# A change to a kernel

A Trainium2 kernel in raw Bass. Each change is traced through the code before it is run; then its result is given, and at the end why.

## The inputs

From the reference program:

~~~python
kernel_name = 'mk_gnn_resnorm_d2_gnn_r8_c1e341'
~~~

The reference program's inputs, by name, type and shape:

~~~text
x: float32 [6250, 256]
src: int32 [106250]
dst: int32 [106250]
edge_type_16: int32 [106250]
L0_gnn_relvectors: float32 [16, 256]
L0_gnn_w_ih: float32 [768, 256]
L0_gnn_w_hh: float32 [768, 256]
L0_gnn_b_ih: float32 [768]
L0_gnn_b_hh: float32 [768]
L1_gnn_W: float32 [256, 256]
~~~

## The kernel

This version passes the check below. Parts that the changes do not touch are left out, as marked.

~~~python
from contextlib import ExitStack
import concourse.bass as bass
from concourse import mybir
F32, BF16, F16, I32 = mybir.dt.float32, mybir.dt.bfloat16, mybir.dt.float16, mybir.dt.int32
ALU, ACT = mybir.AluOpType, mybir.ActivationFunctionType
AX_X = mybir.AxisListType.X
N, D, E, R = 6250, 256, 106250, 16
P = 128
NT = -(-N // P)
LAST = N - (NT - 1) * P
B = NT + 1
C = 832
# ... lines 13 to 17 left out
H = 8
NG = C // H
J = NG + NT - 1
S = 4
SC = 2 * H
KC = -(-C // P)
KROWS = [min(P, C - k * P) for k in range(KC)]
W0 = D + R
RS = W0 + R
FG = 7
U = 4
# ... lines 29 to 32 left out
CH = 4
G = C // CH
# ... lines 35 to 51 stand in the diff
W8 = 2 * U
# ... lines 53 to 59 stand in the diff
QUAD = SUB // CH * 4
LAST_ROOTS = ((44, 2), (46, 2), (48, 1))
LAST_NODES = {44: (40,), 45: (41,), 46: (42,), 47: (43, 44), 48: (45,), 49: (46, 47, 48)}
# ... lines 63 to 69 stand in the diff
class Count:
    def __init__(self, sem):
# ... lines 72 to 78 left out
        self.first, self.per = self.value(), per
# ... lines 80 to 83 left out
def build(nc, x, src, dst, etype, rel, w_ih, w_hh, b_ih, b_hh, w1, out, table0, gdram, xpd):
    ctx = ExitStack()
    with ctx:
        def sb(name, shape, dt=F32):
            return ctx.enter_context(nc.sbuf_tensor(name, shape, dt))
        def sem(name):
            return ctx.enter_context(nc.semaphore(name))
        ps = ctx.enter_context(nc.psum_tensor("ps", [P, 8, 512], F32))
        iota = sb("iota", [P, IO])
        iota_p = sb("iota_p", [P, CH])
        ones_16 = sb("ones_16", [P, P], F16)
        ident = sb("ident", [P, P])
        ones = sb("ones", [P, P])
        zero_bf = sb("zero_bf", [P, P], BF16)
        sums1 = sb("sums1", [P, B * D])
        taken = [0]
        def early(*shape, dt=F32):
# ... lines 101 to 103 left out
            words = size * (4 if dt in (F32, I32) else 2) // 4
            part = sums1[:, taken[0]:taken[0] + words]
            taken[0] += words
            assert taken[0] <= NT * D
            part = part if dt == F32 else part.bitcast(dt)
            if len(shape) == 2:
                part = part.rearrange("p (a b) -> p a b", a=shape[0])
            if len(shape) == 3:
                part = part.rearrange("p (a b c) -> p a b c", a=shape[0], b=shape[1])
# ... lines 113 to 123 left out
        begin_b = taken[0]
# ... lines 125 to 128 left out
        before = early(P)
# ... lines 130 to 134 left out
        def again(first, last):
            at = [first]
            def part(*shape, dt=F32):
                size = 1
                for d in shape:
                    size *= d
                words = size * (4 if dt in (F32, I32) else 2) // 4
                view = sums1[:, at[0]:at[0] + words]
                at[0] += words
                assert at[0] <= last, (at[0], last)
                view = view if dt == F32 else view.bitcast(dt)
                if len(shape) == 2:
                    view = view.rearrange("p (a b) -> p a b", a=shape[0])
                if len(shape) == 3:
                    view = view.rearrange("p (a b c) -> p a b c", a=shape[0], b=shape[1])
                return view
            return part
        wnat = again(end_a - 2 * C, end_a)(2 * G3 // P // 2, D), again(begin_b, begin_b + SUB * P)(2 * G3 // P // 2 + 2, D)
        first = again(begin_b + SUB * P, end_b)
# ... lines 154 to 158 left out
        wide = again(end_a, end_a + KC * P)(KC, P)
        second = again(0, 3 * C)
        degc = second(2, SUB // 2 * B)
        tot = second(CH, SUB // CH, B)
        base1 = second(CH, SUB // CH, B)
        third = again(3 * C, 4 * C)
# ... lines 165 to 176 stand in the diff
        def perm_set(hots, buckets):
            return hots(PB, P, dt=F16), buckets(PB, G, dt=F16), hots(PB, P, dt=F16), hots(PB, P, dt=F16)
        free = again(begin_b, begin_b + SUB * P)
# ... lines 180 to 184 left out
        beside = again(end_a, end_b)
# ... lines 186 to 189 left out
        beside = again(begin_b, end_b)
        gate = beside(2, 2 * D)
        yc, g_out, tA = beside(U, D), beside(2, D), beside(2, D)
        beside = again(end_b, end_b + 2 * W0 + D)
# ... lines 194 to 199 left out
        m16 = sb("m16", [P, C], F16)
        n16 = sb("n16", [P, C], F16)
# ... lines 202 to 205 left out
        col1 = sb("col1", [P, 3, CH])
        upto1 = sb("upto1", [P, CH])
# ... lines 208 to 213 stand in the diff
        plain = KC * P
        dst_c, next_c, src_c, typ_c = (
            rows[:, a * plain:(a + 1) * plain].bitcast(I32).rearrange("p (k s) -> p k s", k=KC) for a in range(4))
        chunk = rows[:, 4 * plain:6 * plain].rearrange("p (k s w) -> p k s w", k=KC, w=2)
        pay0 = rows[:, 6 * plain:6 * plain + 2 * C].rearrange("p (c w) -> p c w", w=2)
# ... lines 219 to 230 stand in the diff
        onehot = sb("onehot", [P, U, H, P])
        sums0 = sb("sums0", [P, B * W0])
        planes = onehot[:, :, :, :].rearrange("p u k v -> p (u k v)")
# ... lines 234 to 241 left out
        def late(*shape, dt=F32):
# ... lines 243 to 245 left out
            words = size * (4 if dt in (F32, I32) else 2) // 4
# ... lines 247 to 253 left out
        perm1 = perm_buffers(late)
        scratch1 = late(2 * G)
# ... lines 256 to 276 left out
        s_slot = [sem(f"s_slot_{k}") for k in range(SC)]
        s_deg_oh, s_deg_mm, s_own = sem("s_deg_oh"), sem("s_deg_mm"), per_layer("s_own")
        s_before, s_degc, s_tot, s_seen = sem("s_before"), sem("s_degc"), sem("s_tot"), sem("s_seen")
        s_o2, s_run, s_prod, s_part = sem("s_o2"), sem("s_run"), sem("s_prod"), sem("s_part")
        s_pm, s_pv, s_pp, s_ext = sem("s_pm"), sem("s_pv"), sem("s_pp"), sem("s_ext")
        s_node_rd = sem("s_node_rd")
        s_marks, s_marks_mm = sem("s_marks"), sem("s_marks_mm")
        s_grp, s_free = map(per_layer, ("s_grp", "s_free"))
        s_upto, s_upto_mm = sem("s_upto"), sem("s_upto_mm")
        s_chunk, s_past, s_plan_mm, s_plan_rd = sem("s_chunk"), sem("s_past"), sem("s_plan_mm"), sem("s_plan_rd")
        s_exp = sem("s_exp")
        s_rows = [sem(f"s_rows{k}") for k in range(S * H)]
        s_ids, s_oh, s_mm, s_acc = map(per_layer, ("s_ids", "s_oh", "s_mm", "s_acc"))
# ... lines 290 to 296 left out
        s_y, s_ve, s_yc, s_ct, s_ycT = (sem(n) for n in ("s_y", "s_ve", "s_yc", "s_ct", "s_ycT"))
        s_whole = sem("s_whole")
# ... lines 299 to 304 stand in the diff
            return t // U if t < LAST_ROOTS[0][0] else next(
                LAST_ROOTS[0][0] // U + k for k, (a, n) in enumerate(LAST_ROOTS) if a <= t < a + n)
# ... lines 307 to 314 left out
        def whole_chunks(engine, t, a, first, done):
            engine.dma_start(t[:, 0:KC - 1, :], a[first:first + (KC - 1) * P * P].rearrange("(k p s) -> p k s", p=P, s=P)
                             ).then_inc(done, 16)
        def last_chunk(engine, t, a, first, done):
            r, at = FULL - (KC - 1) * P, (KC - 1) * P * P + first
            engine.dma_start(t[0:r, KC - 1, :], a[at:at + r * P].rearrange("(p s) -> p s", s=P)).then_inc(done, 16)
            engine.dma_start(t[r:r + 1, KC - 1, 0:REST - first], a[FULL * P + first:E].rearrange("(p s) -> p s", p=1)
                             ).then_inc(done, 16)
        block = ctx.enter_context(nc.Block())
        @block.sync
        def _(sp):
            whole_chunks(sp, dst_c, dst, 0, s_dst_in)
            whole_chunks(sp, next_c, dst, 1, s_dst_in)
            sp.wait_ge(s_pad, 4)
            last_chunk(sp, dst_c, dst, 0, s_dst_in)
            last_chunk(sp, next_c, dst, 1, s_dst_in)
            for a, w in enumerate((w_ih, w_hh)):
                sp.dma_start(wnat[a][:, 0:G3 // P], w.rearrange("(k p) d -> p k d", p=P)).then_inc(s_w, 16)
            sp.dma_start(wnat[1][:, G3 // P:G3 // P + 2], w1.rearrange("(k p) d -> p k d", p=P)).then_inc(s_w, 16)
            sp.dma_start(rel_s[:, :], rel).then_inc(s_w, 16)
            for a, b in enumerate((b_ih, b_hh)):
                sp.dma_start(brow[a], b.rearrange("(a n) -> a n", a=1)).then_inc(s_w, 16)
# ... lines 337 to 341 left out
            def arrived(n, i, s, h):
                for k in range(h):
                    sp.wait_ge(s_rows[s * h + k], i * 16 + (n * NG // S * 16 + 16))
                sp.sem_inc(s_grp[n], 1)
            def groups(n, table, count, ring, h, steps):
                arrived(n, 0, 0, h)
                arrived(n, 0, 1, h)
                sp.wait_ge(s_plan_rd, n + 1)
                for i in range(count // ring - 1):
                    for s in range(ring):
                        done = sp.value_load(table[0:1, bass.ds(i * ring + s, 1)], min_val=1, max_val=steps)
                        sp.wait_ge(s_mm[n], done)
                        sp.sem_inc(s_free[n], 1)
                        arrived(n, i + (s + 2) // ring, (s + 2) % ring, h)
                for s in range(2, ring):
                    arrived(n, count // ring - 1, s, h)
# ... lines 358 to 362 left out
            sp.wait_ge(s_pp, NB + 2)
            for k in range(2):
                sp.wait_ge(s_gst[k], (OWN_A + 1 - k) // 2 * 16)
            own_rows(0, OWN_A // 2, P)
            own_rows(OWN_A // 2, OWN_A - OWN_A // 2, P)
            for k in range(2):
                sp.wait_ge(s_gst[k], (NT + 1 - k) // 2 * 16)
            sp.wait_ge(s_x1, NT)
            sp.wait_ge(s_sums0, 2)
# ... lines 372 to 378 stand in the diff
                             ).then_inc(s_ost, 16)
            for a, tiles in PUTS:
                sp.wait_ge(s_o, a + tiles)
                put(a, tiles, P)
            sp.wait_ge(s_od, NT - ROOTS[-1])
            put(ROOTS[-1], NT - 1 - ROOTS[-1], P)
            put(NT - 1, 1, LAST)
            sp.wait_ge(s_ost, (len(PUTS) + 2) * 16)
        @block.gpsimd
        def _(pool):
# ... lines 389 to 391 left out
            Q.memset(tidx[:, C:C + S * H], 0).then_inc(s_ones, 1)
            Q.memset(ones[:, :], 1.0).then_inc(s_ones, 1)
# ... lines 394 to 484 left out
        def _(dve):
# ... lines 486 to 488 left out
            def note(ins):
                order[0].add(ins)
            def settle():
                dve.wait_ge(order[0].sem, order[0].value())
            def step(ins):
                note(ins)
                settle()
# ... lines 496 to 499 left out
            def floor_of(out_ap, in_ap, unit):
                rounded(out_ap, in_ap, -(unit - 1) / 2, 1.0 / unit)
# ... lines 502 to 604 left out
            def one_hot(out_ap, keys, count, width):
                return V.tensor_tensor(
                    out_ap, ps[:, 6, 0:width].rearrange("p (a v) -> p a v", a=1).to_broadcast([P, count, width]),
                    keys.rearrange("p (k a) -> p k a", a=1).to_broadcast([P, count, width]), ALU.is_equal)
            def hots(j, h, tiles, load=None):
# ... lines 610 to 616 left out
                dest = dve.value_load(steps_v[0][0:1, bass.ds(j * 5 + 4, 1)], min_val=0,
                                      max_val=((S - 1) * H) * RS + W0)
# ... lines 619 to 630 left out
            def evict(j, h, at):
                dve.wait_ge(s_mm[0], j + 1)
                dve.wait_ge(s_acc[0], j + 2)
                dest = sums0[:, bass.ds(at, W0)]
                V.tensor_tensor(dest, dest, ps[:, h, 0:W0], ALU.add).then_inc(s_acc[0], 1)
            def walk(first, last, task=None):
                if first == 0:
                    dve.sem_inc(s_acc[0], 2)
                    for j in range(2):
                        hots(j, j, tiles_of(j))
                tiles = tiles_of(first + 2)
                for j in range(first, last):
                    if task:
                        task(j)
                    at = hots(j + 2, (j + 2) % U, tiles, lambda: sums_at(j))
                    if j < last - 1:
# ... lines 647 to 691 stand in the diff
                V.scalar_tensor_tensor(xp[:, k, 2 * D:G3], ps[:, 2, 0:D], 0.5, bias[:, 3 * D:4 * D],
                                       ALU.mult, ALU.add).then_inc(s_xpv, 1)
# ... lines 694 to 738 left out
            def places(r, h):
# ... lines 740 to 744 left out
                dve.wait_ge(s_part, r * (SUB // 2) + SUB // 2)
                V.tensor_tensor(prod, hots, ps[:, 4:6, 0:SUB // 2 * B], ALU.mult).then_inc(s_prod, 1)
# ... lines 747 to 751 left out
            def split_places(k):
# ... lines 753 to 755 left out
                dve.wait_ge(s_part, (k * 4 + 5) * (SUB // 2))
# ... lines 757 to 759 left out
                step(V.scalar_tensor_tensor(cells(m16[:, :]), cells(n16[:, :]), -float(P), cells(pos),
                                            ALU.mult, ALU.add))
            def chunk_columns():
                for g in range(1, CH):
# ... lines 764 to 772 stand in the diff
                    note(V.tensor_tensor_scan(cum[:, g, :], g1[:, g, :], z1[:, g, :], 0.0, ALU.add, ALU.add))
                settle()
                step(V.tensor_tensor(off, g1, cum, ALU.subtract))
# ... lines 776 to 778 left out
                diagonal = ident[0:NT, 0:NT].rearrange("p (a b) -> p a b", a=1).to_broadcast([NT, CH, NT])
                for c, r in enumerate((cum, dif, e1)):
# ... lines 781 to 787 stand in the diff
                floor_of(n_end[0:NT, :], col1[0:NT, 2, :], P)
                step(V.scalar_tensor_tensor(m_end[0:NT, :], n_end[0:NT, :], -float(P), col1[0:NT, 2, :],
                                            ALU.mult, ALU.add))
                for g in range(CH):
# ... lines 792 to 819 stand in the diff
                dve.wait_ge(s_pp, q + 1)
# ... lines 821 to 835 stand in the diff
                    dve.wait_ge(s_marks_mm, g)
                note(V.tensor_scalar(marks_n[0:NT, 0, :], iota[0:NT, 0:G], n_end[0:NT, g:g + 1], None, ALU.is_gt))
                note(V.tensor_scalar(marks_n[0:NT, 1, :], iota[0:NT, 0:G], n_end[0:NT, g:g + 1], None, ALU.is_equal))
                step(V.tensor_scalar(marks_m[0:NT, :], iota[0:NT, 0:P], m_end[0:NT, g:g + 1], None, ALU.is_ge))
                dve.sem_inc(s_marks, 1)
            def extract(g, scratch):
                part = slice(g * G, (g + 1) * G)
                hb, lo = scratch[:, 0:G], scratch[:, G:2 * G]
                dve.wait_ge(s_pp, (g + 1) * NB + 2)
                dve.wait_ge(s_marks_mm, g + 1)
                bank = 2 if g else 0
                step(V.tensor_scalar(hb, ps[:, 7, G:2 * G], -(P - 1) / 2, 1.0 / P, ALU.add, ALU.mult))
                step(V.tensor_scalar(hb, hb, MAGIC, None, ALU.add))
                step(V.tensor_scalar(hb, hb, MAGIC, None, ALU.subtract))
                step(V.scalar_tensor_tensor(lo, hb, -float(P), ps[:, 7, G:2 * G], ALU.mult, ALU.add))
                note(V.scalar_tensor_tensor(tkey[:, part], ps[:, bank, 0:G], float(P), lo, ALU.mult, ALU.add))
                step(V.scalar_tensor_tensor(hb, ps[:, 7, 0:G], 8.0, hb, ALU.mult, ALU.add))
                step(V.tensor_copy(tidx[:, part], hb))
                dve.sem_inc(s_ext, 1)
                dve.sem_inc(s_tix, G // (S1 * H1))
# ... lines 856 to 884 left out
            def node_beside(t, u, tiles, now=None, more=True):
                j = t + WIN
                at = hots(j + 2, (u + 2) % U, tiles, lambda: sums_at(j))
                tiles = tiles_of(j + 3) if more else None
# ... lines 889 to 899 left out
            def whole(t):
                dve.wait_ge(s_h, t + 1)
                part = sums1[:, t * D:(t + 1) * D]
                V.scalar_tensor_tensor(part, ps[:, (5, 7)[t % 2], 0:D], deg_rs[:, t:t + 1], sums0[:, t * W0:t * W0 + D],
                                       ALU.mult, ALU.add).then_inc(s_whole, 1)
            def spread(t, u):
                dve.wait_ge(s_whole, t + 1)
                dve.sem_inc(s_vgo, 1)
                note(V.bn_stats(st_all[:, u, :], sums1[:, bass.ds(t * D, D)]))
            def moments(u):
                settle()
                dve.sem_inc(s_vgo, 1)
                note(V.bn_aggr(mv_all[:, u, :], st_all[:, u, :]))
            def collect(t, tiles):
                settle()
                note(V.tensor_scalar(ve_all[:, bass.ds(t, tiles)], mv_all[:, 0:tiles, 1], EPS, None, ALU.add))
                note(V.tensor_scalar(mean_all[:, bass.ds(t, tiles)], mv_all[:, 0:tiles, 0], -1.0, None, ALU.mult))
            def final_roots(a, z):
                part = slice(a, z)
                settle()
                step(V.tensor_scalar(half_all[:, part], ve_all[:, part], -0.5, None, ALU.mult))
                roots(rs_all[:, part], ve_all[:, part], half_all[:, part], sq_all[:, part], root_all[:, part], ALU.add)
                step(V.tensor_tensor(mean_all[:, part], mean_all[:, part], rs_all[:, part], ALU.mult))
                dve.sem_inc(s_shift, 1)
            V.memset(zero_bf[:, :], 0.0).then_inc(s_zero, 1)
# ... lines 925 to 936 stand in the diff
            step(V.tensor_tensor(wide, dst_c, next_c, ALU.is_gt))
            step(V.reduce_sum(flag[:, 0:1], wide.rearrange("p k s -> p (k s)"), axis=AX_X))
# ... lines 939 to 1006 left out
            def placing_step(j):
# ... lines 1008 to 1014 left out
                if j == PLAN + 1:
                    degree_roots()
                if j == PLAN + 2:
# ... lines 1018 to 1024 stand in the diff
                    split_places((r - SPLIT_LAG) // 4)
                if j == WIN - 2:
# ... lines 1027 to 1038 left out
            dve.wait_ge(s_pp, BATCHES + 2)
            gates(0, 0)
            tiles = tiles_of(WIN + 2)
            for u in range(U):
                tiles = node_beside(u, u, tiles, BATCHES + u if u < 2 else None, u < U - 1)
            for i in range(4):
                tiles = tiles_of(i * W8 + (WIN + U + 2))
                for u in range(W8):
                    tiles = node_beside(i * W8 + (U + u), u, tiles, None, u < W8 - 1)
            tiles = tiles_of(WIN + U + 4 * W8 + 2)
            for u in range(2 * U):
                tiles = node_beside(U + 4 * W8 + u, u, tiles, None, u < 2 * U - 1)
            for t in range(J - WIN, NT):
# ... lines 1052 to 1055 left out
                if t == J - WIN:
                    dve.wait_ge(s_acc[0], J + 2)
                    extract(0, ttyp.bitcast(F32))
                for first, tiles in LAST_ROOTS:
                    if first + tiles - 1 == t:
                        node_roots(first, first % U, tiles)
            settle()
            step(V.memset(sums1[:, (NT - 1) * D:B * D], 0.0))
# ... lines 1064 to 1091 stand in the diff
                moments(t % U)
                if t == NT - 2:
# ... lines 1094 to 1096 left out
            for t in range(ROOTS[-1], NT):
                part = sums1[:, t * D:(t + 1) * D]
# ... lines 1099 to 1101 left out
        def _(act):
# ... lines 1103 to 1113 left out
            for w, (dest, bank) in enumerate(((tkey, 6), (ttyp, 2))):
                act.wait_ge(s_exp, w + 2)
                for c, (a, z) in enumerate(((0, 512), (512, C))):
                    A.copy(dest[:, a:z], ps[:, bank + c, 0:z - a]).then_inc(s_keys, 1)
            at = 0
            for dest in weight_tiles():
                act.wait_ge(s_wtr, at + 1)
                A.copy(dest, ps[:, TURN[at % len(TURN)], 0:P]).then_inc(s_wcp, 1)
# ... lines 1122 to 1289 left out
        def _(pe):
# ... lines 1291 to 1316 left out
            def count(ready, done):
                pe.wait_ge(ready, 1)
                M.matmul(ps[:, 2, 0:B], ones[:, :], counts[:, 0, :], start=True, stop=True)
                M.matmul(ps[:, 3, 0:B], before, counts[:, 0, :], start=True, stop=True).then_inc(done, 1)
# ... lines 1321 to 1325 left out
            def expand():
# ... lines 1327 to 1338 left out
                M.matmul(ps[:, 0, 0:B], ones[0:B, :], rowset[0:B, 7, :], start=False, stop=True).then_inc(s_cuts_mm, 1)
            def plan():
                pe.wait_ge(s_past, 1)
                pe.wait_ge(s_keys, 4)
                M.matmul(ps[:, 2, 0:J], ones[0:NT, :], past[0:NT, :], start=True, stop=True)
                M.matmul(ps[:, 3, 0:J], colrep[0:NT, :], past[0:NT, :], start=True, stop=True).then_inc(s_plan_mm, 1)
# ... lines 1345 to 1358 stand in the diff
                prod.then_inc(s_mm[n], 1)
            def walk(first, last, beside=None):
                for j in range(first, last):
# ... lines 1362 to 1373 stand in the diff
                                    start=start and a == 0, stop=not start and a + P >= width)
                return last
# ... lines 1376 to 1411 left out
            def x_unit(j):
                t = (j - FIRST) // 2
                if (j - FIRST) % 2 == 0 and t < NT:
                    hidden(t)
                elif (j - FIRST) % 2 and t + 1 < NT:
# ... lines 1417 to 1430 stand in the diff
                    last = M.matmul(ps[64:65, 7, g * NG1:(g + 1) * NG1], upto1[0:NG1, g:g + 1], ident[0:NG1, 0:NG1],
                                    start=True, stop=True)
                last.then_inc(s_upto_mm, 1)
            def counting_step(j):
# ... lines 1435 to 1437 left out
                if j == CLOSE - 1:
                    clear(4, SUB // 2 * B, False)
                    clear(5, SUB // 2 * B, False).then_inc(s_deg_mm, 1)
# ... lines 1441 to 1450 left out
            def placing_step(j):
# ... lines 1452 to 1454 left out
                if j == PLAN:
                    plan_nodes()
# ... lines 1457 to 1464 stand in the diff
                if j >= PERMUTE + 2 and (j - PERMUTE) % 2 == 0:
                    q = (j - PERMUTE) // 2 - 1
                    pe.wait_ge(s_pm, q * 2 + 2)
                    batch(q, set_of(q))
            def batch(at, slot):
                pe.wait_ge(s_pv, at * (2 * PB) + 2 * PB)
                for k in range(PB):
                    for w in range(2):
                        last = M.matmul(ps[:, 7, w * G:(w + 1) * G], slot[2 + w][:, k, :], slot[1][:, k, :],
                                        start=False, stop=False)
                last.then_inc(s_pp, 1)
            def begin_chunk(g):
                if g:
                    pe.wait_ge(s_ext, g)
# ... lines 1479 to 1486 left out
            def counts_over(t, k):
# ... lines 1488 to 1490 left out
                M.transpose(ps[0:R, 2, D:D + P], red[:, k, D:W0], ident[:, :]).then_inc(s_cn, 1)
# ... lines 1492 to 1500 left out
            def inputs(t):
# ... lines 1502 to 1506 left out
                for c in range(2):
                    last = M.matmul(ps[:, 4, 0:D], redT[:, c * P:c * P + P], wT[:, 0, c, 2 * D:G3],
# ... lines 1509 to 1515 stand in the diff
                last.then_inc(s_ct, 1)
            def second(t):
                pe.wait_ge(s_ycT, t + 1)
                if t > 1:
                    pe.wait_ge(s_whole, t - 1)
                for c in range(2):
                    last = M.matmul(ps[:, (5, 7)[t % 2], 0:D], sT[:, t % 2, c * P:c * P + P], w1T[:, c, :],
                                    start=(c == 0), stop=(c == 1))
                last.then_inc(s_h, 1)
            def node_beside(t, u, now=None):
# ... lines 1526 to 1529 left out
                if now is not None:
                    pe.wait_ge(s_pm, now * 2 + 2)
# ... lines 1532 to 1557 left out
            pe.wait_ge(s_acc[0], J + 2)
            marks(0)
            for t in range(J - WIN, NT):
                if t < NT - 2:
                    counts_over(t + 2, t % 2)
                if t < NT - 1:
# ... lines 1564 to 1598 stand in the diff
    import numpy as _np
    import concourse.bacc as _bacc
# ... lines 1601 to 1615 left out
~~~

## The check

Each version is built for the chip and then run in the instruction-level simulator with its race detector on. The run must end, and the outputs must be finite and agree with the reference within bounds. A version can fail by a data race, a semaphore race, a deadlock, NaN or inf, wrong values, a read of memory that it has not written, or a refusal by the build. The simulator fills memory that was never written with NaN and refuses most reads of bytes that still belong to an earlier tile.

## Change 1, to the kernel above

~~~diff
--- before.py
+++ after.py
@@ -35,17 +35,27 @@
 H1 = 4
 S1 = 4
 NG1 = G // H1
-J1 = NG1 + NT - 1
+STEP1 = (2, 2, 2, 4)
+LONG = 3
+NH = tuple(G // h for h in STEP1)
+JH = tuple(n + NT - 1 for n in NH)
+AT1 = tuple(sum(JH[:g]) for g in range(CH + 1))
+J1 = AT1[CH]
+JL = AT1[LONG]
 SUB = 16
 RND = C // SUB
 PB = 8
 NB = G // PB
 LOOPED = NB // U * U
-THIRDS = NB // U
+SPOTS = tuple(q * 9 // 2 for q in range(NB))
+BATCH_LAG = 5
+MARK = SPOTS[-1] + 4
+EXTRACT = SPOTS[-1] + 12
+OWN_STEPS = 16
 ROOTS = (16, 32, 44)
 PUTS = ((0, 7), (7, 7), (14, 7), (21, 7), (28, 7), (35, 9))
 BANKS1 = (0, 1, 3, 4)
-IO = max(J, G)
+IO = max(J, G, max(JH))
 WIN = NG + U
 OWN_A = 19
 OWN_B = 1 + -(-(NT - 1 - OWN_A) // FG)
@@ -53,7 +63,7 @@
 COUNTING = 41
 CLOSE = FIRST + COUNTING
 PLACE = CLOSE + 2
-PLAN = PLACE + 1
+PLAN = PLACE
 PERMUTE = PLACE + 8
 BATCHES = (WIN - PERMUTE) // 2
 SPLIT_LAG = 5
@@ -63,7 +73,7 @@
 GUESS = 0x5f3759df
 MAGIC = 1.5 * 2.0 ** 23
 EPS = 1e-5
-assert NG1 + NT - 1 == J1 and PUTS[-1][0] + PUTS[-1][1] == ROOTS[-1] and S == S1 == U and NB - THIRDS * U == 2 and WIN + 3 * U + 4 * W8 == J and BATCHES + 2 == NB and WIN % U == 0 and (J1 - (3 * THIRDS + 2) * U) % (5 * U) == 0 and not any(t % U for t in ROOTS) and NT % 2 == 1 and NT % FG == 0 and NG % (2 * S) == 0 and NG1 // S1 % 2 == 1 and C % (2 * SC) == 0 and J % U == 0 and J1 % U == 0
+assert JH[0] == JH[1] == JH[2] and JL == 3 * JH[0] and JL <= 512 and SPOTS[-1] + BATCH_LAG + 1 < EXTRACT < NH[0] + 24 and OWN_STEPS < 19 and not any(n % U for n in JH) and not any(n % (H1 * S1 // h) for n, h in zip(NH, STEP1)) and PUTS[-1][0] + PUTS[-1][1] == ROOTS[-1] and S == S1 == U and WIN + 3 * U + 4 * W8 == J and BATCHES + 2 == NB and WIN % U == 0 and not any(t % U for t in ROOTS) and NT % 2 == 1 and NT % FG == 0 and NG % (2 * S) == 0 and NG1 // S1 % 2 == 1 and C % (2 * SC) == 0 and J % U == 0 and J1 % U == 0
 assert C * P >= E and C % (S * H) == 0 and RND % U == 0 and SUB % CH == 0 and NG1 % S1 == 0 and G % PB == 0
 assert WIN >= NG + U and B * SUB <= 1024 and FIRST + 2 * (NT - 1) + 1 < WIN
 assert PLACE + RND - 1 < PLACE + SPLIT_LAG + RND - 4 < WIN and FIRST % 2 == 0 and RND % 4 == 0 and QUAD == 2 * PB
@@ -165,12 +175,12 @@
         t1, e1, st1, z1 = (third(CH, B) for _ in range(4))
         planned = again(0, 3 * C)
         g0, g1, cum, off, dif, sq = (planned(CH, B) for _ in range(6))
-        past1 = planned(CH, J1)
+        past1 = planned(J1)
         colrep1 = planned(CH, P)
         deg_half, deg_sq, deg_root = (planned(NT) for _ in range(3))
-        planned = again(begin_b, begin_b + SUB * P // 2)
-        node_t1 = planned(CH * J1)
-        grp1 = planned(CH * J1)
+        planned = again(begin_b, begin_b + SUB * P // 2 + P)
+        node_t1 = planned(J1)
+        grp1 = planned(J1)
         def perm_buffers(part):
             return [(part(PB, P, dt=F16), part(PB, G, dt=F16), part(PB, P, dt=F16), part(PB, P, dt=F16))
                     for _ in range(2)]
@@ -208,6 +218,7 @@
         counts = sb("counts", [P, 1, B])
         flag = sb("flag", [P, 1])
         flag_i = sb("flag_i", [P, 1], I32)
+        odd_p = sb("odd_p", [P, 1])
         limit_p, below, share_p = sb("limit_p", [P, 1]), sb("below", [P, 1]), sb("share_p", [P, 1])
         deg_rs = sb("deg_rs", [P, NT])
         rows = sb("rows", [P, (S * H + 1) * RS - R])
@@ -219,12 +230,12 @@
         brow = a32[0:1, 0:G3], b32[0:1, 0:G3]
         node_p = sb("node_p", [P, J + 2])
         upto = sb("upto", [P, 1])
-        steps_i = sb("steps_i", [65, CH * J1 * 2 + 8], I32)
+        steps_i = sb("steps_i", [65, J1 * 2 + 8], I32)
         steps_v = (steps_i[0:1, 0:(J + 2) * 5], steps_i[32:33, :])
         steps0 = steps_v[0].rearrange("p (j w) -> p j w", w=5)
         steps1 = steps_v[1].rearrange("p (j w) -> p j w", w=2)
         free_i, free1_i = steps_i[64:65, 0:P], steps_i[64:65, P:P + CH * NG1]
-        node_p1 = sb("node_p1", [P, CH * J1 + 4])
+        node_p1 = sb("node_p1", [P, J1 + 4])
         tkey = sb("tkey", [P, C])
         tidx = sb("tidx", [P, C + S * H], I32)
         ids = sb("ids", [P, 2, S * H], I32)
@@ -299,6 +310,10 @@
         s_rd, s_h, s_gev, s_x1, s_o = (sem(n) for n in ("s_rd", "s_h", "s_gev", "s_x1", "s_o"))
         def counted(j):
             return range((j - FIRST) * RND // COUNTING, (j - FIRST + 1) * RND // COUNTING)
+        def chunk_of(j):
+            return next((g for g in range(CH) if j < AT1[g + 1]), CH - 1)
+        def steps_of(g):
+            return slice(AT1[g], AT1[g + 1])
         def set_of(q):
             return perm0[2 if q == NB - 1 else q % 2]
         def group_of(t):
@@ -372,7 +387,8 @@
             for t in range(OWN_A, NT - 1, FG):
                 own_rows(t, min(FG, NT - 1 - t), P)
             own_rows(NT - 1, 1, LAST)
-            groups(1, free1_i, CH * NG1, S1, H1, CH * J1)
+            sp.sem_inc(s_grp[1], S1 - 1)
+            groups(1, free1_i, CH * NG1, S1, H1, J1)
             def put(t, tiles, rws):
                 sp.dma_start(out[bass.ds(t * P, rws + (tiles - 1) * P), :].rearrange("(s p) d -> p s d", p=rws),
                              sums1[0:rws, bass.ds(t * D, tiles * D)].rearrange("p (s d) -> p s d", d=D)
@@ -647,45 +663,44 @@
                         tiles = tiles_of(j + 3)
                     evict(j, j % 2, at)
             def walk_second(first, last, task=None, done=None):
-                body = last - first
                 def load(j):
-                    return dve.value_load(steps_v[1][0:1, bass.ds(j * 2 + 1, 1)], min_val=0,
-                                          max_val=NT * D + CH * NG1 - 1)
-                def node_hots(j, h, word):
-                    tiles = ((word & (D - 1)) * H1).with_bounds(min_val=0, max_val=C - H1)
+                    return dve.value_load(steps_v[1][0:1, bass.ds(j * 2 + 1, 1)], min_val=0, max_val=NT * D + D - 1)
+                def node_hots(j, word):
+                    g, h = chunk_of(j), j % U
+                    wide = STEP1[g]
+                    tiles = (word & (D - 1)).with_bounds(min_val=0, max_val=G - wide)
                     V.scalar_tensor_tensor(
-                        onehot[:, h, 0:H1, :],
-                        tkey[:, bass.ds(tiles, H1)].rearrange("p (k a) -> p k a", a=1).to_broadcast([P, H1, P]),
-                        node_p1[:, bass.ds(j, 1)],
-                        ps[:, 6, 0:P].rearrange("p (a v) -> p a v", a=1).to_broadcast([P, H1, P]),
+                        onehot[:, h, 0:wide, :],
+                        tkey[:, g * G:(g + 1) * G][:, bass.ds(tiles, wide)].rearrange("p (k a) -> p k a", a=1
+                                                                                     ).to_broadcast([P, wide, P]),
+                        node_p1[:, j:j + 1],
+                        ps[:, 6, 0:P].rearrange("p (a v) -> p a v", a=1).to_broadcast([P, wide, P]),
                         ALU.subtract, ALU.is_equal).then_inc(s_oh[1], 1)
                 if first == 0:
                     dve.sem_inc(s_acc[1], U)
                     for j in range(U - 1):
-                        node_hots(j, j, load(j))
-                for i in range((last - first) // body):
-                    words = {U - 1: load(i * body + (first + U - 1))}
-                    for u in range(body):
-                        j = i * body + (first + u)
-                        if task:
-                            task(i, u)
-                        if done is not None:
-                            whole(i * body + (done + u))
-                        node_hots(j + (U - 1), (j + U - 1) % U, words[u + U - 1])
-                        if done is not None:
-                            spread(i * body + (done + u), u % U)
-                        if u < body - 1:
-                            words[u + U] = load(j + U)
-                        word = words[u] if u in words else load(j)
-                        at = (word & (255 * D)).with_bounds(min_val=0, max_val=NT * D)
-                        dve.wait_ge(s_mm[1], j + 1)
-                        dve.wait_ge(s_acc[1], j + U)
-                        dest = sums1[:, bass.ds(at, D)]
-                        V.tensor_tensor(dest, dest, ps[:, BANKS1[j % U], 0:D], ALU.add).then_inc(s_acc[1], 1)
-                        if done is not None:
-                            moments(u % U)
-                            if u % U == U - 1:
-                                collect(i * body + (done + u - U + 1), U)
+                        node_hots(j, load(j))
+                words = {first + U - 1: load(first + U - 1)}
+                for j in range(first, last):
+                    if task:
+                        task(j)
+                    if done is not None:
+                        whole(j - first + done)
+                    node_hots(j + U - 1, words[j + U - 1])
+                    if done is not None:
+                        spread(j - first + done, (j - first) % U)
+                    if j < last - 1:
+                        words[j + U] = load(j + U)
+                    word = words[j] if j in words else load(j)
+                    at = (word & (255 * D)).with_bounds(min_val=0, max_val=NT * D)
+                    dve.wait_ge(s_mm[1], j + 1)
+                    dve.wait_ge(s_acc[1], j + U)
+                    dest = sums1[:, bass.ds(at, D)]
+                    V.tensor_tensor(dest, dest, ps[:, BANKS1[j % U], 0:D], ALU.add).then_inc(s_acc[1], 1)
+                    if done is not None:
+                        moments((j - first) % U)
+                        if (j - first) % U == U - 1:
+                            collect(j - first + done - U + 1, U)
             def add_x_part(t, k):
                 dve.wait_ge(s_xp, t + 1)
                 V.tensor_tensor(xp[:, k, 0:2 * D], ps[:, 3, :], bias[:, 0:2 * D], ALU.add).then_inc(s_xpv, 1)
@@ -764,9 +779,11 @@
                     part = slice(g * G, (g + 1) * G)
                     step(V.tensor_scalar(n16[:, part], n16[:, part], float(g * G), None, ALU.subtract))
             def plan_columns():
-                floor_of(g0, st1, H1 * P)
+                for part in (slice(0, LONG), slice(LONG, CH)):
+                    floor_of(g0[:, part], st1[:, part], STEP1[part.start] * P)
                 step(V.tensor_scalar(cum, e1, 1.0, None, ALU.subtract))
-                floor_of(g1, cum, H1 * P)
+                for part in (slice(0, LONG), slice(LONG, CH)):
+                    floor_of(g1[:, part], cum[:, part], STEP1[part.start] * P)
                 step(V.tensor_tensor(g1, g1, g0, ALU.subtract))
                 step(V.tensor_scalar(g1, g1, 1.0, 1.0, ALU.add, ALU.max))
                 for g in range(CH):
@@ -781,7 +798,7 @@
                     step(V.tensor_tensor(sq[0:NT, :, 0:NT], r[0:NT, :, 0:NT], diagonal, ALU.mult))
                     step(V.reduce_sum(col1[0:NT, c, :], sq[0:NT, :, 0:NT], axis=AX_X))
                 for g in range(CH):
-                    note(V.tensor_scalar(past1[0:NT, g, :], iota[0:NT, 0:J1], col1[0:NT, 0, g:g + 1], None, ALU.is_ge))
+                    note(V.tensor_scalar(past1[0:NT, steps_of(g)], iota[0:NT, 0:JH[g]], col1[0:NT, 0, g:g + 1], None, ALU.is_ge))
                     note(V.tensor_scalar(colrep1[0:NT, g, :], ones[0:NT, :], col1[0:NT, 1, g:g + 1], None, ALU.mult))
                 settle()
                 dve.sem_inc(s_past, 1)
@@ -792,28 +809,49 @@
                     note(V.tensor_scalar(n_end[0:NT, g:g + 1], n_end[0:NT, g:g + 1], float(g * G), None, ALU.subtract))
             def plan_nodes():
                 dve.wait_ge(s_plan_mm, 2)
-                note(V.tensor_copy(node_t1, ps[:, 7, 0:CH * J1]))
-                note(V.tensor_scalar(node_p1[:, 0:CH * J1], ps[:, 7, 0:CH * J1], float(P), None, ALU.mult))
+                nodes_in(slice(0, JL), 0)
                 settle()
                 dve.sem_inc(s_node_rd, 1)
+            def nodes_in(part, at):
+                from_bank = ps[:, 7, at:at + part.stop - part.start]
+                note(V.tensor_copy(node_t1[:, part], from_bank))
+                note(V.tensor_scalar(node_p1[:, part], from_bank, float(P), None, ALU.mult))
+            def groups_in(g, at):
+                part = steps_of(g)
+                step(V.tensor_tensor(grp1[:, part], ps[:, 7, at:at + JH[g]], iota[:, 0:JH[g]], ALU.add))
+                step(V.tensor_scalar(grp1[:, part], grp1[:, part], float(NH[g] - 1), None, ALU.min))
+                step(V.tensor_scalar(past1[0:NG1, part], grp1[0:NG1, part],
+                                     (odd_p[0:NG1, 0:1] if g < LONG else iota_p[0:NG1, 0:1]), None, ALU.is_le))
             def plan_groups():
                 dve.wait_ge(s_plan_mm, 3)
+                for g in range(LONG):
+                    groups_in(g, AT1[g])
+                dve.sem_inc(s_node_rd, 1)
+            def plan_rest():
+                dve.wait_ge(s_plan_mm, 4)
+                nodes_in(slice(JL, J1), 0)
+                groups_in(LONG, JH[LONG])
+                step(V.reduce_sum(upto1[0:NG1, 0:LONG], past1[0:NG1, 0:JL].rearrange("p (g j) -> p g j", g=LONG),
+                                  axis=AX_X))
+                step(V.reduce_sum(upto1[0:NG1, LONG:CH], past1[0:NG1, JL:J1].rearrange("p (g j) -> p g j", g=CH - LONG),
+                                  axis=AX_X))
+                dve.sem_inc(s_upto, 1)
                 for g in range(CH):
-                    part = slice(g * J1, (g + 1) * J1)
-                    step(V.scalar_tensor_tensor(grp1[:, part], ps[:, 7, part], float(g * NG1), iota[:, 0:J1],
-                                                ALU.add, ALU.add))
-                    step(V.tensor_scalar(grp1[:, part], grp1[:, part], float(g * NG1 + NG1 - 1), None, ALU.min))
-                    step(V.tensor_scalar(past1[0:NG1, g, :], grp1[0:NG1, part], iota_p[0:NG1, g:g + 1], None, ALU.is_le))
-                step(V.reduce_sum(upto1[0:NG1, :], past1[0:NG1], axis=AX_X))
-                dve.sem_inc(s_upto, 1)
-                note(V.tensor_scalar(steps1[:, 0:CH * J1, 0], grp1[32:33, :], 1.0, None, ALU.add))
-                note(V.scalar_tensor_tensor(steps1[:, 0:CH * J1, 1], node_t1[32:33, :], float(D), grp1[32:33, :],
+                    part = steps_of(g)
+                    note(V.tensor_scalar(steps1[:, part, 0], grp1[32:33, part],
+                                         float((g * NG1 + S1) * H1 // STEP1[g]), None, ALU.add))
+                settle()
+                for g in range(CH):
+                    part = steps_of(g)
+                    note(V.tensor_scalar(grp1[32:33, part], grp1[32:33, part], float(STEP1[g]), None, ALU.mult))
+                settle()
+                note(V.scalar_tensor_tensor(steps1[:, 0:J1, 1], node_t1[32:33, :], float(D), grp1[32:33, :],
                                             ALU.mult, ALU.add))
             def plan_releases():
                 dve.wait_ge(s_upto_mm, 2)
                 for g in range(CH):
                     part = slice(g * NG1, (g + 1) * NG1)
-                    note(V.tensor_scalar(free1_i[:, part], ps[64:65, 7, part], float(g * J1), None, ALU.add))
+                    note(V.tensor_scalar(free1_i[:, part], ps[64:65, 7, part], float(AT1[g]), None, ALU.add))
                 settle()
                 dve.sem_inc(s_plan_rd, 1)
             def offset_hots(q):
@@ -821,15 +859,19 @@
                 one_hot(set_of(q)[0], m16[:, bass.ds(q * PB, PB)], PB, P).then_inc(s_pm, 1)
             def bucket_hots(q):
                 one_hot(set_of(q)[1], n16[:, bass.ds(q * PB, PB)], PB, G).then_inc(s_pm, 1)
-            def permute_in(g, first, bufs, every, per):
-                def task(i, u):
-                    if u % every == 0:
-                        q = u // every
-                        slot = bufs[q % 2]
-                        at = i * per + (g * NB + first + q)
+            def second_tasks(g):
+                def task(j):
+                    k = j - AT1[g]
+                    if k in SPOTS:
+                        at = (g + 1) * NB + SPOTS.index(k)
+                        slot = perm1[at % 2]
                         dve.wait_ge(s_pp, at + 1)
-                        one_hot(slot[0], m16[:, bass.ds(at * PB, PB)], PB, P).then_inc(s_pm, 1)
-                        one_hot(slot[1], n16[:, bass.ds(at * PB, PB)], PB, G).then_inc(s_pm, 1)
+                        one_hot(slot[0], m16[:, at * PB:(at + 1) * PB], PB, P).then_inc(s_pm, 1)
+                        one_hot(slot[1], n16[:, at * PB:(at + 1) * PB], PB, G).then_inc(s_pm, 1)
+                    if k == MARK:
+                        mark(g + 1)
+                    if k == EXTRACT:
+                        extract(g + 1, scratch1)
                 return task
             def mark(g):
                 if g:
@@ -925,12 +967,13 @@
             note(V.memset(sums0[:, NT // 2 * W0:B * W0], 0.0))
             step(V.memset(steps_i[:, :], 0))
             note(V.memset(steps0[:, J:J + 2, 4:5], W0))
-            note(V.memset(node_p1[:, CH * J1:CH * J1 + 4], 0.0))
+            note(V.memset(node_p1[:, J1:J1 + 4], 0.0))
             step(V.memset(node_p[:, J:J + 2], 0.0))
             dve.wait_ge(s_const, 5)
             step(V.tensor_copy(before_16, before))
             dve.sem_inc(s_before, 1)
             note(V.tensor_scalar(limits, iota[:, 0:B], float(P), float(P), ALU.mult, ALU.add))
+            note(V.tensor_scalar(odd_p[:, :], iota_p[:, 0:1], 2.0, 1.0, ALU.mult, ALU.add))
             note(V.tensor_scalar(limit_p[:, :], iota_p[:, 0:1], float(P), float(P), ALU.mult, ALU.add))
             note(V.memset(counts[:, 0, :], 0.0))
             dve.wait_ge(s_dst_in, 96)
@@ -1018,7 +1061,9 @@
                     plan_nodes()
                 if j == PLAN + 4:
                     plan_groups()
-                if j == PLAN + 6:
+                if j == PLAN + 5:
+                    plan_rest()
+                if j == PLAN + 7:
                     plan_releases()
                     dve.sem_inc(s_pp, 2)
                 if r >= SPLIT_LAG and (r - SPLIT_LAG) % 4 == 0 and r < SPLIT_LAG + RND:
@@ -1064,28 +1109,17 @@
             dve.sem_inc(s_sums0, 1)
             dve.wait_ge(s_x1, NT)
             dve.wait_ge(s_own[0], 2 * 16)
-            for g in range(CH):
-                at = g * J1
-                if g == CH - 1:
-                    walk_second(at, at + NG1)
-                    walk_second(at + NG1, at + NG1 + 2)
-                    for a, z in zip((0,) + ROOTS, ROOTS):
-                        walk_second(at + NG1 + 2 + a, at + NG1 + 2 + z, done=a)
-                        final_roots(a, z)
-                    walk_second(at + NG1 + 2 + ROOTS[-1], at + J1, done=ROOTS[-1])
-                    break
+            for g in range(LONG):
                 if g == 0:
-                    walk_second(at, at + 3 * U, permute_in(1, 0, perm1, 3, U))
+                    walk_second(0, OWN_STEPS, second_tasks(0))
                     dve.wait_ge(s_own[1], OWN_B * 16)
-                    walk_second(at + 3 * U, at + THIRDS * 3 * U, permute_in(1, U, perm1, 3, U))
-                else:
-                    walk_second(at, at + THIRDS * 3 * U, permute_in(g + 1, 0, perm1, 3, U))
-                at += THIRDS * 3 * U
-                walk_second(at, at + U, permute_in(g + 1, THIRDS * U, perm1, 2, 2))
-                mark(g + 1)
-                walk_second(at + U, at + 2 * U)
-                extract(g + 1, scratch1)
-                walk_second(at + 2 * U, (g + 1) * J1)
+                walk_second(AT1[g] + (OWN_STEPS if g == 0 else 0), AT1[g + 1], second_tasks(g))
+            at = JL + NG1
+            walk_second(JL, at + 2)
+            for a, z in zip((0,) + ROOTS, ROOTS):
+                walk_second(at + 2 + a, at + 2 + z, done=a)
+                final_roots(a, z)
+            walk_second(at + 2 + ROOTS[-1], J1, done=ROOTS[-1])
             for t in range(NT - 3, NT):
                 whole(t)
                 spread(t, t % U)
@@ -1345,14 +1379,21 @@
                 pe.wait_ge(s_upto, 1)
                 M.matmul(ps[64:65, 2, 0:P], upto[:, 0:1], ident[:, :], start=True, stop=True).then_inc(s_upto_mm, 1)
             def walk_step(n, width, j, u):
-                q, stride = ((H, RS), (H1, D))[n]
+                g = chunk_of(j)
+                q, stride = (H, RS) if n == 0 else (STEP1[g], D)
                 h = (u % 2, BANKS1[u % U])[n]
-                group = pe.value_load(steps_v[n][0:1, bass.ds(j * (5, 2)[n] + (3, 0)[n], 1)], min_val=1,
-                                      max_val=(NG, CH * NG1)[n])
-                at = ((group - 1) & (S - 1)) * (q * stride)
+                if n == 0:
+                    group = pe.value_load(steps_v[0][0:1, bass.ds(j * 5 + 3, 1)], min_val=1, max_val=NG)
+                    ready, at = group, ((group - 1) & (S - 1)) * (q * stride)
+                else:
+                    parts = H1 // q
+                    word = pe.value_load(steps_v[1][0:1, bass.ds(j * 2, 1)], min_val=S1 * parts,
+                                         max_val=(CH * NG1 + S1) * parts)
+                    ready = word if parts == 1 else (word >> 1).with_bounds(min_val=S1, max_val=CH * NG1 + S1)
+                    at = (word & (S1 * parts - 1)) * (q * stride)
                 pe.wait_ge(s_acc[n], j + 1)
                 pe.wait_ge(s_oh[n], (j + 1) * (2 - n))
-                pe.wait_ge(s_grp[n], group)
+                pe.wait_ge(s_grp[n], ready)
                 for k in range(q):
                     prod = M.matmul(ps[:, h, 0:width], onehot[:, u % U, k, :],
                                     rows[:, bass.ds(at + k * stride, width)], start=(k == 0), stop=(k == q - 1))
@@ -1362,12 +1403,11 @@
                     walk_step(0, W0, j, j % U)
                     if beside:
                         beside(j)
-            def walk_second(first, last, body, beside=None):
-                for i in range((last - first) // body):
-                    for u in range(body):
-                        walk_step(1, D, i * body + (first + u), u)
-                        if beside:
-                            beside(i, u)
+            def walk_second(first, last, beside=None):
+                for j in range(first, last):
+                    walk_step(1, D, j, j % U)
+                    if beside:
+                        beside(j)
             def clear(bank, width, start=True):
                 for a in range(0, width, P):
                     last = M.matmul(ps[:, bank, a:min(a + P, width)], zero_bf[:, :], zero_bf[:, 0:min(P, width - a)],
@@ -1417,14 +1457,19 @@
                     turn_x(t + 1, (t + 1) % 2)
             def plan_nodes():
                 pe.wait_ge(s_past, 2)
-                M.matmul(ps[:, 7, 0:CH * J1], ones[0:NT, :], past1[0:NT].rearrange("p g j -> p (g j)"),
-                         start=True, stop=True).then_inc(s_plan_mm, 1)
+                M.matmul(ps[:, 7, 0:JL], ones[0:NT, :], past1[0:NT, 0:JL], start=True, stop=True
+                         ).then_inc(s_plan_mm, 1)
             def plan_groups():
                 pe.wait_ge(s_node_rd, 1)
-                for g in range(CH):
-                    last = M.matmul(ps[:, 7, g * J1:(g + 1) * J1], colrep1[0:NT, g, :], past1[0:NT, g, :],
+                for g in range(LONG):
+                    last = M.matmul(ps[:, 7, steps_of(g)], colrep1[0:NT, g, :], past1[0:NT, steps_of(g)],
                                     start=True, stop=True)
                 last.then_inc(s_plan_mm, 1)
+            def plan_rest():
+                pe.wait_ge(s_node_rd, 2)
+                M.matmul(ps[:, 7, 0:JH[LONG]], ones[0:NT, :], past1[0:NT, JL:J1], start=True, stop=True)
+                M.matmul(ps[:, 7, JH[LONG]:2 * JH[LONG]], colrep1[0:NT, LONG, :], past1[0:NT, JL:J1],
+                         start=True, stop=True).then_inc(s_plan_mm, 1)
             def plan_releases():
                 pe.wait_ge(s_upto, 2)
                 for g in range(CH):
@@ -1457,8 +1502,10 @@
                 if j == PLAN + 2:
                     plan_groups()
                 if j == PLAN + 4:
+                    plan_rest()
+                if j == PLAN + 5:
                     plan_releases()
-                if j == PLAN + 6:
+                if j == PLAN + 7:
                     pe.wait_ge(s_plan_rd, 2)
                     begin_chunk(0)
                 x_unit(j)
@@ -1509,7 +1556,7 @@
                                     start=(c == 0), stop=(c == 1))
                 last.then_inc(s_gi, 1)
             def turn_sums(t):
-                pe.wait_ge(s_acc[1], (CH - 1) * J1 + NG1 + t + U)
+                pe.wait_ge(s_acc[1], JL + NG1 + t + U)
                 pe.wait_ge(s_ycT, t)
                 for c in range(2):
                     last = M.transpose(ps[:, 2, c * P:c * P + P], sums1[:, t * D + c * P:t * D + c * P + P], ident[:, :])
@@ -1564,35 +1611,26 @@
                     inputs(t + 1)
                 if t < NT - 2:
                     sums_over(t + 2, t % 2)
-            for g in range(CH):
-                at = g * J1
-                if g == CH - 1:
-                    walk_second(at, at + NG1, NG1)
-                    pe.wait_ge(s_ext, CH)
-                    for t in range(NT - 1):
-                        walk_step(1, D, at + NG1 + t, t % U)
-                        if t:
-                            second(t - 1)
-                        turn_sums(t)
-                    second(NT - 2)
-                    turn_sums(NT - 1)
-                    second(NT - 1)
-                    break
-                ahead = (g + 1) * NB
-                def earlier(i, u):
-                    k = i * 3 * U + u
-                    if k > 3 and k % 3 == 1:
-                        batch(ahead + k // 3 - 1, perm1[(k // 3 - 1) % 2])
-                def rest(i, u):
-                    if u in (1, 3, 5):
-                        batch(ahead + THIRDS * U + u // 2 - 1, perm1[(u // 2 + 1) % 2])
-                    if u == 6:
+            for g in range(LONG):
+                def beside(j):
+                    k = j - AT1[g] - BATCH_LAG
+                    if k in SPOTS:
+                        at = (g + 1) * NB + SPOTS.index(k)
+                        batch(at, perm1[at % 2])
+                    if k == SPOTS[-1] + 1:
                         marks(g + 1)
                 begin_chunk(g + 1)
-                walk_second(at, at + THIRDS * 3 * U, 3 * U, earlier)
-                at += THIRDS * 3 * U
-                walk_second(at, at + 2 * U, 2 * U, rest)
-                walk_second(at + 2 * U, (g + 1) * J1, (g + 1) * J1 - at - 2 * U)
+                walk_second(AT1[g], AT1[g + 1], beside)
+            walk_second(JL, JL + NG1)
+            pe.wait_ge(s_ext, CH)
+            for t in range(NT - 1):
+                walk_step(1, D, JL + NG1 + t, t % U)
+                if t:
+                    second(t - 1)
+                turn_sums(t)
+            second(NT - 2)
+            turn_sums(NT - 1)
+            second(NT - 1)
 _INS = ['x', 'src', 'dst', 'edge_type_16', 'L0_gnn_relvectors', 'L0_gnn_w_ih', 'L0_gnn_w_hh', 'L0_gnn_b_ih',
         'L0_gnn_b_hh', 'L1_gnn_W']
 def kernel(**inputs):
~~~

### Trace

1. The diff in order.
- Constants: STEP1, NH, JH, AT1, J1, JL, SPOTS, MARK, EXTRACT, OWN_STEPS; THIRDS goes; PLAN moves from PLACE+1 to PLACE.
- Views in sums1: past1 becomes flat [P, J1]; node_t1 and grp1 grow.
- Tensors: odd_p is new, steps_i and node_p1 grow.
- SP: three extra increments of s_grp[1], max J1.
- DVE: walk_second, plan_columns, plan_nodes, plan_groups, new plan_rest, plan_releases, second_tasks, the driver.
- PE: walk_step, plan_nodes, plan_groups, plan_rest, turn_sums, the driver.

2. Constants. NT=49, C=832, G=208, NG1=52, NB=26. NH=(104,104,104,52), JH=(152,152,152,100), AT1=(0,152,304,456,556), JL=456, J1=556. SPOTS runs 0,4,9,13,...,112; MARK=116, EXTRACT=124. The new assert needs 112+6=118 < 124 < 128, 16 < 19, 456 <= 512, JH divisible by 4, 104 divisible by 8 and 52 by 4. All hold. BATCHES+2==NB gives 24 with FIRST=8, PLACE=51, PERMUTE=59.

3. Space. planned in 0..2496: 1200 + 556 + 512 + 147 = 2415, which fits. node_t1 and grp1 take 1112 of 1024+128=1152. steps_i has 1120 columns; steps_v[0] needs 154*5=770 and free1_i ends at 336. SBUF grows by 1248+608+4 bytes; the total cannot be formed from the printed lines.

4. Do the bigger views hit live data? past1, colrep1 and deg_* overlay `second` (degc 0..800, tot 800..1600, base1 1600..2400); the earlier views already reached 2259, inside base1. Their last readers, and the plan's start at PLACE, are in left-out lines. grp1 now reaches begin_b+1112; `free` overlays that range, but offset_hots(0) has `dve.wait_ge(s_pp, q + 1)` and the first increment is `dve.sem_inc(s_pp, 2)` at PLAN+7, after grp1's last reader in plan_rest is settled. So permute writes are ordered; some other owners of those words stay unseen.

5. Plan handshake between PE and DVE. PE PLAN: bank 7 columns 0:456, s_plan_mm 2. DVE PLAN+2: reads, settles, s_node_rd 1. PE PLAN+2: waits 1, overwrites 0:456, s_plan_mm 3. DVE PLAN+4: three groups_in, each ending in a step, then s_node_rd 2. PE PLAN+4: waits 2, writes 0:100 and 100:200, s_plan_mm 4. DVE PLAN+5: waits 4, s_upto 2. PE PLAN+5: waits 2, writes partition 64, s_upto_mm 2. DVE PLAN+7: waits it, s_plan_rd 2. PE PLAN+7: waits that, begins chunk 0. DVE runs task(j) before evict(j), PE runs beside(j) after step j, so each wait meets an increment that does not depend on it. No cycle, and no bank 7 access is unordered.

6. past1 reuse. plan_groups overwrites columns 0:JL after s_plan_mm 3, when PE has read them. Columns JL:J1 still hold the node comparison when PE's plan_rest reads them, and groups_in(3, 100) overwrites them only after s_plan_mm 4. It reads columns 100:200, exactly where PE put the group product; nodes_in reads 0:100.

7. Numbers. The local group is ps + iota, limited to NH-1. For long chunks the release compares it with odd_p = 2p+1, so group p of four columns is done after local halves 2p and 2p+1; odd_p is written after `dve.wait_ge(s_const, 5)`. For chunk 3 iota_p column 0 serves. upto1 is split as (g j) with 3x152 and 1x100. AT1[g] is added in plan_releases, maximum 556.

8. Step words. Word 0 is local + (52g+4)*parts. Chunk 0, step 0: 0+8=8, ready 8>>1=4, at 8&7=0. Chunk 1, local 5: 5+112=117, ready 58 = global group 54 plus 4, at 117&7=5, i.e. ring slot 2, second half; 54&3=2 agrees. Chunk 3, local 51: 51+160=211, ready 211 = 207+4. s_grp is 3 + (global+1) once a group has arrived, by `sp.sem_inc(s_grp[1], S1 - 1)`; so the wait is exact. Address maximum is 7*512+512=4096 words, inside rows. Word 1 is node*256 + local*STEP; 103*2=206 and 51*4=204 stay below 256 and within G-wide. The grp1 scaling is settled on both sides.

9. First trips of DVE's walk. s_acc[1] gets 4, hots 0..2, word 3 loaded. j=0: hots 3, load 4, load 0, wait s_mm 1 and s_acc 4. PE j=0 waits s_acc 1, s_oh 1, s_grp. Middle j=152: slot 0 in both, as every AT1 is a multiple of 4; chunk_of gives 1 in hots, PE and tkey slice. Last j=555: hots 558 reads word and node_p1 column 558, inside 560 and zeroed by the memsets.

10. Batches. DVE at SPOTS[q] waits s_pp at+1, which means batch at-2 is done; PE ran it at step SPOTS[q-2]+5 = SPOTS[q]-4, which needs nothing DVE has yet to do. Does PE's batch know that slot[1], the bucket hots, is written? It comes after walk_step(k+5), whose s_acc wait needs the evict of k+1, issued after the hots on the strict-FIFO VectorE queue the Trainium skill describes. The lag exceeds the former four steps, and s_pv still gates slots 2 and 3. Parity at%2 equals q%2 since NB is even.

11. Mark and extract. mark(g+1) at 116, batch 25 at 117, marks at 118, extract at 124 waiting (g+2)*26+2 and s_marks_mm. PE step 118 needs nothing of DVE later than hots 118, issued at its step 115, and mark(g+1), at its step 116, so extract cannot block it.

12. Ring. SP releases group m and then awaits m+2. At the chunk edge SP waits for group 52, which needs extract(1) at step 124; releasing 51 may wait, yet PE needs neither before step 152, and slot 0 was freed by group 48. No deadlock.

13. Own rows and tail. In chunk 0 every tile takes at least one step, so node <= j; steps 0..15 touch tiles below OWN_A=19 before the s_own[1] wait. In chunk 3, 456+52+2+44=554, and the last two steps handle whole 44 and 45, leaving 46..48. turn_sums waits 508+t+4, matching at most 52+t steps for tiles 0..t. PE's u=t%U equals j%U since 508 is a multiple of 4.

14. Forecast. No fault follows from the printed lines. The riskiest new access is grp1 running into begin_b+1024..1112 while PLAN moves earlier; the permute side is closed by `dve.wait_ge(s_pp, q + 1)`, some other tenants are not printed. The version is expected to pass, with a race there or lack of space as the residual risk.

Verdict before the run: it passes the check (chance of passing: 77 in 100).

### Result

The version passed the check. It also gave the right result on a Trainium2 chip.

## Why change 1 passed

A near version failed with a data race:

~~~text
PsumBankConflict: PSUM bank conflict (core 0): DVE READ(ps) and the earlier PE WRITE(ps) both use PSUM bank 4, partitions 0-31, and nothing orders them: the earlier instruction is PE instruction #1495 and engine DVE is only synchronized with PE instructions through #1494.
Prior Instruction I-42760 :  PE Matmult wait:S[s_past]>=2 out=[dt.float32@ps_set+2460:[[4096, 128], [1, 100]]] in=[dt.float32@sums1_set+1656:[[12800, 49], [1, 100]], dt.float32@ones_set:[[128, 49], [1, 128]]] start_tensor_calc=True stop_tensor_calc=True tile_size=(64, 128) tile_position=(0, 0) 
[cut]
~~~

From that version to this one (the hunks that bear on the fault; 4 others are left out):

~~~diff
--- before.py
+++ after.py
@@ -56,5 +56,4 @@
 PUTS = ((0, 7), (7, 7), (14, 7), (21, 7), (28, 7), (35, 9))
 BANKS1 = (0, 1, 3, 4)
-REST_AT = 512 - JH[LONG]
 IO = max(J, G, max(JH))
 WIN = NG + U
@@ -780,8 +779,4 @@
                     part = slice(g * G, (g + 1) * G)
                     step(V.tensor_scalar(n16[:, part], n16[:, part], float(g * G), None, ALU.subtract))
-            def plan_part(part):
-                if part.start < JL:
-                    return ps[:, 7, part]
-                return ps[:, 4, REST_AT + part.start - JL:REST_AT + part.stop - JL]
             def plan_columns():
                 for part in (slice(0, LONG), slice(LONG, CH)):
@@ -815,18 +810,26 @@
             def plan_nodes():
                 dve.wait_ge(s_plan_mm, 2)
-                for part in (slice(0, JL), slice(JL, J1)):
-                    from_bank = plan_part(part)
-                    note(V.tensor_copy(node_t1[:, part], from_bank))
-                    note(V.tensor_scalar(node_p1[:, part], from_bank, float(P), None, ALU.mult))
+                nodes_in(slice(0, JL), 0)
                 settle()
                 dve.sem_inc(s_node_rd, 1)
+            def nodes_in(part, at):
+                from_bank = ps[:, 7, at:at + part.stop - part.start]
+                note(V.tensor_copy(node_t1[:, part], from_bank))
+                note(V.tensor_scalar(node_p1[:, part], from_bank, float(P), None, ALU.mult))
+            def groups_in(g, at):
+                part = steps_of(g)
+                step(V.tensor_tensor(grp1[:, part], ps[:, 7, at:at + JH[g]], iota[:, 0:JH[g]], ALU.add))
+                step(V.tensor_scalar(grp1[:, part], grp1[:, part], float(NH[g] - 1), None, ALU.min))
+                step(V.tensor_scalar(past1[0:NG1, part], grp1[0:NG1, part],
+                                     (odd_p[0:NG1, 0:1] if g < LONG else iota_p[0:NG1, 0:1]), None, ALU.is_le))
             def plan_groups():
                 dve.wait_ge(s_plan_mm, 3)
-                for g in range(CH):
-                    part = steps_of(g)
-                    step(V.tensor_tensor(grp1[:, part], plan_part(part), iota[:, 0:JH[g]], ALU.add))
-                    step(V.tensor_scalar(grp1[:, part], grp1[:, part], float(NH[g] - 1), None, ALU.min))
-                    step(V.tensor_scalar(past1[0:NG1, part], grp1[0:NG1, part],
-                                         (odd_p[0:NG1, 0:1] if g < LONG else iota_p[0:NG1, 0:1]), None, ALU.is_le))
+                for g in range(LONG):
+                    groups_in(g, AT1[g])
+                dve.sem_inc(s_node_rd, 1)
+            def plan_rest():
+                dve.wait_ge(s_plan_mm, 4)
+                nodes_in(slice(JL, J1), 0)
+                groups_in(LONG, JH[LONG])
                 step(V.reduce_sum(upto1[0:NG1, 0:LONG], past1[0:NG1, 0:JL].rearrange("p (g j) -> p g j", g=LONG),
                                   axis=AX_X))
@@ -1453,14 +1458,17 @@
             def plan_nodes():
                 pe.wait_ge(s_past, 2)
-                M.matmul(ps[:, 4, REST_AT:512], ones[0:NT, :], past1[0:NT, JL:J1], start=True, stop=True)
                 M.matmul(ps[:, 7, 0:JL], ones[0:NT, :], past1[0:NT, 0:JL], start=True, stop=True
                          ).then_inc(s_plan_mm, 1)
             def plan_groups():
                 pe.wait_ge(s_node_rd, 1)
-                M.matmul(ps[:, 4, REST_AT:512], colrep1[0:NT, LONG, :], past1[0:NT, JL:J1], start=True, stop=True)
                 for g in range(LONG):
                     last = M.matmul(ps[:, 7, steps_of(g)], colrep1[0:NT, g, :], past1[0:NT, steps_of(g)],
                                     start=True, stop=True)
                 last.then_inc(s_plan_mm, 1)
+            def plan_rest():
+                pe.wait_ge(s_node_rd, 2)
+                M.matmul(ps[:, 7, 0:JH[LONG]], ones[0:NT, :], past1[0:NT, JL:J1], start=True, stop=True)
+                M.matmul(ps[:, 7, JH[LONG]:2 * JH[LONG]], colrep1[0:NT, LONG, :], past1[0:NT, JL:J1],
+                         start=True, stop=True).then_inc(s_plan_mm, 1)
             def plan_releases():
                 pe.wait_ge(s_upto, 2)
~~~

The place most easily broken is where chunk 3's plan products stand in PSUM. The long chunks fill bank 7 columns 0:456, leaving 56 for a chunk that needs 100.

The near version put them in bank 4 with `M.matmul(ps[:, 4, REST_AT:512], ...)`. REST_AT is 412 and bank 4 starts at 2048, giving the message's `ps_set+2460`. DVE also reads that bank: `V.tensor_tensor(prod, hots, ps[:, 4:6, 0:SUB // 2 * B], ALU.mult)` takes columns 0:400, and the wait printed just before it is on `s_part`. It is the likely reader, as DVE was synchronized through #1494 and the matmul is #1495. Starting at column 412, past those 400, separated columns, not banks. The rule, from the message and the Trainium skill's PSUM page, is that a conflict goes by bank and quadrant, so disjoint columns do not help.

This version reuses bank 7 in a second round. `pe.wait_ge(s_node_rd, 2)` holds PE until `groups_in` has settled its bank 7 reads, and `dve.wait_ge(s_plan_mm, 4)` holds DVE until both products exist. The plan no longer writes bank 4.

The trace in hindsight. Step 5 decided it: its handshake values (s_plan_mm 2, 3, 4; s_node_rd 1, 2) recount correctly and close the bank 7 reuse. The trace did not ask why the last chunk avoids bank 4, where the near version failed.

Step 3 is false in one number: "1248+608+4 bytes". node_p1 grows from 404 to 560 columns, 156 words, so 624 bytes.

Step 4 rested on left-out lines for the other users of the overlaid words. Step 5 did too, for what x_unit's helpers touch. Step 10 leaned on the strict-FIFO queue, with the ACT lines behind s_pv unprinted. Its "former four steps" holds for the first 24 batches of a chunk; in `rest` the last two came three steps after their hots, so the new lag of five still exceeds both.

The pass settles, for this run, the doubts about space, grp1's longer range and the earlier PLAN.

To carry over. When a plan's matmul output is moved into spare columns of a PSUM bank, list every other engine's access to that bank and find the wait that orders each one. An assert that the columns are disjoint does not prevent a bank conflict.
